# A change to a kernel

A Trainium2 kernel in raw Bass. Each change is traced through the code before it is run; then its result is given, and at the end why.

## The inputs

The reference program's inputs, by name, type and shape:

~~~text
L0_attn_hidden_states: float32 [2, 1024, 256]
L0_attn_Wq: float32 [2048, 256]
L0_attn_Wk: float32 [512, 256]
L0_attn_Wv: float32 [512, 256]
L0_attn_Wo: float32 [256, 2048]
L0_ffn_gate_w: float32 [64, 256]
L0_ffn_w_gate_up: float32 [64, 352, 256]
L0_ffn_w_down: float32 [64, 256, 176]
L0_ffn_ws_gate_up: float32 [704, 256]
L0_ffn_ws_down: float32 [256, 352]
~~~

## The kernel

This version passes the check below. Parts that the changes do not touch are left out, as marked.

~~~python
from contextlib import ExitStack
import numpy as np
import concourse.bass as bass
from concourse import mybir
F32 = mybir.dt.float32
F32R = mybir.dt.float32r
BF16 = mybir.dt.bfloat16
I32 = mybir.dt.int32
U32 = mybir.dt.uint32
ALU = mybir.AluOpType
ACT = mybir.ActivationFunctionType
AX = mybir.AxisListType
P = 128
B, S, H = 2, 1024, 256
# ... lines 15 to 19 left out
TILES = T // P
BT = S // P
WCOLS = (GROUP + 2) * HD
EPS_LN = 1e-5
E, TOPK, FFN = 64, 6, 176
SHARED = 2
WAYS = TOPK
# ... lines 27 to 33 left out
MAX_BLOCKS = T * TOPK // BLK + E - 1
# ... lines 35 to 39 left out
GT = 4
GROUPS = TILES // GT
EARLY = BT
LATE = TILES - EARLY
NORMED = EARLY + 4
# ... lines 45 to 66 left out
SPLIT_W = [-16, 16]
SPLIT_WO = [2, 34]
TURNED_V_ROUNDS = ROUNDS
EXCHANGED_ROUNDS = 3
EARLY_DVE = {(1, 55): [(0, "stats", 0), (0, "stats", 1)], (1, 57): [(0, "stats", 2)], (1, 58): [(0, "stats", 3)],
             (1, 59): [(0, "moments", 0), (0, "moments", 1)], (1, 61): [(0, "inverse", 0)], (1, 62): [(0, "norm", 0)],
             (1, 63): [(0, "norm", 1), (0, "norm", 2)], (2, 3): [(0, "norm", 3)], (2, 7): [(1, "stats", 0)],
             (2, 11): [(1, "stats", 1)], (2, 15): [(1, "stats", 2)], (2, 18): [(1, "stats", 3)],
             (2, 19): [(1, "moments", 0), (1, "moments", 1)], (2, 21): [(0, "top", 0)], (2, 22): [(0, "top", 1)],
# ... lines 76 to 101 stand in the diff
                                               + [2 * STEPS + 55 + 2 * f for f in range(SENDS // 2 - 2)]
                                               + [3 * STEPS + 41 + 2 * f for f in range(GT)]
                                               + [3 * STEPS + 48 + f for f in range(SENDS // 2 - GT)])}
def early_at(schedule, k, n):
    for way_in in ((k, n), (k - 1, n + STEPS), (k + 1, n - STEPS)):
        if way_in in schedule:
            return schedule[way_in]
    return None
def fill_of(f):
# ... lines 111 to 114 left out
def early_bank(k, n):
    for kind, uses in (("turn", EARLY_TURN), ("logits", EARLY_LOGITS), ("place", EARLY_PLACE)):
        if early_at(uses, k, n) is not None and not (kind != "place" and beside_scores(n)):
            return kind, early_at(uses, k, n)
# ... lines 119 to 128 left out
def score_cols(n):
    at_col, spans = score_spans(n)
    return slice(at_col, at_col + spans[-1][1])
# ... lines 132 to 142 left out
def fill_at(n):
    for kind, positions in FILLS.items():
        if at(positions, n) is not None:
# ... lines 146 to 149 left out
def runs(i, per, first, last):
    return i is not None and not (first and i < per) and not (last and i >= per)
# ... lines 152 to 160 left out
def attention(nc, dram, resid, consts):
    with ExitStack() as ctx:
        def sb(name, shape, dt=F32):
            return ctx.enter_context(nc.sbuf_tensor(name, shape, dt))
        def sem(name):
            return ctx.enter_context(nc.semaphore(name))
        def pair_of(name, shape, dt):
            return [sb(f"{name}{i}", shape, dt) for i in range(2)]
        x_raw = sb("x_raw", [P, HK, HALF])
# ... lines 170 to 178 left out
        turned = pair_of("turned", [P, HALF], F32)
        pt_hi, pt_lo = pair_of("pt_hi", [P, BT, 2 * P], F32R), pair_of("pt_lo", [P, BT, 2 * P], F32R)
        cos, sin = sb("cos", [P, S]), sb("sin", [P, S])
        probs = sb("probs", [P, 2, S])
        v_turning = sb("v_turning", [P, HALF])
        rows = sb("early_rows", [P, RING_ROWS, ROW])
        neg_max, row_sum, row_inv = sb("neg_max", [P, 4]), sb("row_sum", [P, 16]), sb("row_inv", [P, 16])
        empty = sb("empty", [P, ROW])
        ident_bf, causal = sb("ident_bf", [P, P], BF16), sb("causal", [P, P], BF16)
# ... lines 188 to 205 stand in the diff
        proj_ps = ctx.enter_context(nc.psum_tensor("proj_ps", [P, 512], F32))
        tables_in, resid_in = sem("tables_in"), sem("resid_in")
        x_in, w_in, wo_in, empty_out = sem("x_in"), sem("w_in"), sem("wo_in"), [sem(f"empty_out{g}") for g in range(GROUPS)]
        consts_made, const_step = sem("consts_made"), sem("const_step")
        x_hi_made, x_split = sem("x_hi_made"), sem("x_split")
        w_hi_made, w_split = sem("w_hi_made"), sem("w_split")
        wo_hi_made, wo_split = sem("wo_hi_made"), sem("wo_split")
        filled = {kind: sem(f"filled_{kind}") for kind in ("rope", "T", "V", "O")}
# ... lines 214 to 216 left out
        v_hi_made, v_split, resid_added = sem("v_hi_made"), sem("v_split"), sem("resid_added")
        scored, max_made, exped, inv_made = sem("scored"), sem("max_made"), sem("exped"), sem("inv_made")
        transposed, pt_hi_made, pt_split = sem("transposed"), sem("pt_hi_made"), sem("pt_split")
        o_summed, o_hi_made, o_split = sem("o_summed"), sem("o_hi_made"), sem("o_split")
        early_consts, gate_in = sem("early_consts"), sem("early_gate_in")
        stats_made, moments_made, variance_made = sem("early_stats_made"), sem("early_moments_made"), sem("early_variance_made")
        deviation_made, inv_dev_made, normed = sem("early_deviation_made"), sem("early_inv_dev_made"), sem("early_normed")
        turned_x, xt_made, logits_made, logits_taken = sem("early_turned"), sem("early_xt_made"), sem("early_logits_made"), sem("early_logits_taken")
# ... lines 225 to 231 stand in the diff
            return len(FILLS[kind])
        def w_cols(kind, i):
            head = {"K": GROUP, "V": GROUP + 1, "T": GROUP + 1}.get(kind, i % GROUP)
            return slice(head * HD, (head + 1) * HD)
        def half(kind, i):
            return i // GROUP % 2 if kind == "Q" else i % 2
        def kv_of(kind, i):
            return i // (2 * GROUP) % 2 if kind == "Q" else i // 2 % 2
# ... lines 240 to 243 left out
        def turned_into(kind, i):
            if kind == "K":
                cols = slice(half(kind, i) * HALF, (half(kind, i) + 1) * HALF)
# ... lines 247 to 253 left out
        def lower_parts(eng, ops, k, n, first, last):
            i = x_part(k, n, first, last)
            if i is not None:
                cols = slice(i % 2 * HALF, (i % 2 + 1) * HALF)
# ... lines 258 to 268 left out
        def _(sp):
            sp.dma_start(cos[:], dram["cos"]).then_inc(tables_in, 16)
            sp.dma_start(sin[:], dram["sin"]).then_inc(tables_in, 16)
            def body(k, first, last):
                def kv_at(i):
                    return (k + i // SPLITS) % (NKV // KV_ROUND) * KV_ROUND + i % SPLITS
                for step in range(FIRST, FIRST + STEPS):
                    n = step + LOAD_AHEAD
                    i = x_part(k, n, first, last)
                    if i is not None:
# ... lines 279 to 290 left out
                    if first and step == FIRST + STEPS - 1:
                        sp.dma_start(resid[:], dram["x"].rearrange("(i p) c -> p i c", p=P)).then_inc(resid_in, 16)
# ... lines 293 to 301 left out
                    if not first and step % EMPTY_EVERY == 0:
                        c = (k * STEPS + step) // EMPTY_EVERY + -FIRST // EMPTY_EVERY
                        sp.wait_ge(scored, now(k, STEPS, step - 8))
                        sp.dma_start(dram["empty"][c], empty[0:AREAS, :].unsqueeze(1).broadcast_to([AREAS, EMPTY_ROWS, ROW])).then_inc(empty_out[c * GROUPS // EMPTY_DMAS], 16)
# ... lines 306 to 312 left out
        def _(pool):
# ... lines 314 to 336 left out
            pool.iota(expert_ids[:], [[1, E]], base=0, channel_multiplier=0,
# ... lines 338 to 343 left out
            pool.iota(goes_with[:, :, :, 0], [[P * WAYS, EARLY], [1, WAYS]], base=0, channel_multiplier=WAYS,
                      allow_small_or_imprecise_dtypes=True).then_inc(early_consts, 1)
            pool.wait_ge(early_consts, 7)
            pool.wait_ge(tables_in, 32)
            def send(f):
                g, t, way = fill_of(f)
                pool.wait_ge(rows_filled, f + 1)
                pool.wait_ge(slots_made, g * TOPK + way + 1)
                pool.wait_ge(empty_out[g], 16 * EMPTY_DMAS // GROUPS)
                pool.indirect_dma_start(
                    out=dram["rows"], out_offset=bass.IndirectOffsetOnAxis(ap=slots_int[:, t, way:way + 1], axis=0),
# ... lines 355 to 360 stand in the diff
                    if use and use[0] in "KQ" and runs(use[1], per(use[0]), first, last):
                        r = rope_of(*use)
                        hi, lo = turned_into(*use)
                        pool.wait_ge(turn_hi_made, now(k, len(ROPES), r + 1))
                        nc.gpsimd.tensor_tensor(lo, turned[r % 2][:], hi.bitcast(F32), ALU.subtract).then_inc(turn_split, 1)
                        made["split"] += 1
                    use = fill_at(n - 1)
                    if use and use[0] in "KQ" and runs(use[1], per(use[0]), first, last):
                        r = rope_of(*use)
                        pos = slice(half(*use) * HALF, (half(*use) + 1) * HALF)
                        pool.wait_ge(proj_taken, now(k, len(ROPES), r + 1))
                        if exchanged(k, *use):
# ... lines 373 to 381 left out
                            nc.gpsimd.tensor_tensor(turned[r % 2][0:64], taken[r % 2][64:128], cos[64:128, pos], ALU.mult).then_inc(cos_made, 1)
                            pool.wait_ge(cos_made, 2 * now(k, len(ROPES), r) + 1)
                            nc.gpsimd.tensor_tensor(turned[r % 2][64:128], taken[r % 2][0:64], cos[0:64, pos], ALU.mult).then_inc(cos_made, 1)
                            pool.wait_ge(cos_made, 2 * now(k, len(ROPES), r + 1))
                        else:
                            pool.wait_ge(turn_split, now(k, len(ROPES), r - 1))
                            nc.gpsimd.tensor_tensor(turned[r % 2][:], taken[r % 2][:], cos[:, pos], ALU.mult).then_inc(cos_made, 2)
                            pool.wait_ge(cos_made, 2 * now(k, len(ROPES), r + 1))
                        made["turn"] += 1
                        pool.wait_ge(sin_made, now(k, len(ROPES), r + 1))
                        nc.gpsimd.tensor_tensor(turned[r % 2][:], turned[r % 2][:], turn_sin[r % 2][:],
                                                ALU.add).then_inc(turn_made, 1)
                    if not first:
                        lower_parts(pool, nc.gpsimd, k, n, first, last)
                        made["x"] += x_part(k, n, first, last) is not None
                        for name, positions in (("w", SPLIT_W), ("wo", SPLIT_WO)):
# ... lines 398 to 403 stand in the diff
        @block.scalar
        def _(act):
            act.sem_inc(x_hi_made, SPLITS)
            act.sem_inc(w_hi_made, SPLITS)
            act.sem_inc(wo_hi_made, SPLITS)
            act.sem_inc(proj_taken, len(ROPES))
            act.sem_inc(turn_hi_made, len(ROPES))
            act.sem_inc(v_hi_made, per("V"))
            act.sem_inc(v_taken, per("T"))
# ... lines 413 to 415 left out
            def body(k, first, last):
                for n in range(FIRST, FIRST + STEPS):
# ... lines 418 to 466 left out
                    if i is not None:
# ... lines 468 to 480 left out
                    g = early_at(EARLY_DEVIATION, k, n)
                    if g is not None:
                        tiles = slice(GT * g, GT * (g + 1))
                        act.wait_ge(variance_made, g + 1)
                        nc.scalar.activation(deviation[:, tiles], deviation[:, tiles], ACT.Sqrt).then_inc(deviation_made, 1)
                    turn = early_at(EARLY_TURN, k, n - 1)
                    if turn is not None:
# ... lines 488 to 491 left out
                        if g > 0:
                            act.wait_ge(slots_made, TOPK * g)
                        nc.scalar.activation(xt[:, :, 2 * h * P:2 * (h + 1) * P].rearrange("p k (i t) -> p k i t", i=2),
                                             turn_bank(n - 1).rearrange("p (i k t) -> p k i t", k=HK, i=2), ACT.Copy).then_inc(xt_made, 1)
                    g = early_at(EARLY_LOGITS, k, n - 1)
                    if g is not None:
                        act.wait_ge(logits_made, g + 1)
                        nc.scalar.activation(logits, turn_bank(n - 1)[:, 0:GT * E].rearrange("p (i e) -> p i e", e=E),
                                             ACT.Copy).then_inc(logits_taken, 1)
                    g = early_at(EARLY_EXP, k, n)
                    if g is not None:
                        act.wait_ge(shifted_made, g + 1)
                        nc.scalar.activation(logits, logits, ACT.Exp)
                        nc.scalar.activation(exp_top[:], exp_top[:], ACT.Exp).then_inc(exps_made, 1)
                    if k * STEPS + n in EARLY_FILL:
                        f = EARLY_FILL[k * STEPS + n]
                        g, t, way = fill_of(f)
                        act.wait_ge(weights_made, g + 1)
# ... lines 510 to 512 left out
                        nc.scalar.activation(rows[:, f % RING_ROWS, 0:H], resid[:, t, :], ACT.Copy)
# ... lines 514 to 517 left out
        def _(dve):
# ... lines 519 to 527 left out
            def then(ins):
                steps[0] += 1
                ins.then_inc(early_step, 1)
                dve.wait_ge(early_step, steps[0])
            def route(k, n):
                g = early_at(EARLY_PLACE, k, n - 1)
                if g is not None:
                    dve.wait_ge(placed, g + 1)
                    if g > 0:
                        dve.wait_ge(base_moved, g)
                        dve.wait_ge(slots_made, TOPK * g)
                    dve.tensor_tensor(slot_of, proj_ps[:, 0:GT * E].rearrange("p (i e) -> p i e", e=E),
                                      base[:].unsqueeze(1).broadcast_to([P, GT, E]), ALU.add).then_inc(slot_of_made, 1)
                    dve.wait_ge(slot_of_made, g + 1)
                    dve.tensor_tensor(base[:], proj_ps[:, GT * E:(GT + 1) * E], base[:], ALU.add).then_inc(base_moved, 1)
                for g, part, i in early_at(EARLY_DVE, k, n) or []:
                    route_part(g, part, i)
            def route_part(g, part, i):
# ... lines 546 to 557 stand in the diff
                if part == "inverse":
                    dve.wait_ge(deviation_made, g + 1)
                    dve.reciprocal(inv_dev[:, tiles], deviation[:, tiles]).then_inc(inv_dev_made, 1)
                if part == "norm":
                    t = GT * g + i
                    dve.wait_ge(inv_dev_made, g + 1)
                    dve.tensor_scalar(resid[:, t, :], resid[:, t, :], moments[:, t, 0:1], inv_dev[:, t:t + 1],
                                      ALU.subtract, ALU.mult).then_inc(normed, 1)
                if part == "top":
                    dve.wait_ge(logits_taken, g + 1)
                    for t in (2 * i, 2 * i + 1):
                        dve.max(top[:, t, :], logits[:, t, :]).then_inc(top_made, 1)
                if part == "ids":
                    dve.wait_ge(top_made, GT * (g + 1))
                    for t in (2 * i, 2 * i + 1):
                        dve.max_index(top_at[:, t, :], top[:, t, :], logits[:, t, :]).then_inc(ids_made, 1)
                if part == "mask":
                    if i == 0:
                        dve.wait_ge(ids_made, GT * (g + 1))
# ... lines 577 to 586 stand in the diff
                    dve.tensor_tensor(logits, logits, top[:, :, 0:1].broadcast_to([P, GT, E]), ALU.subtract)
                    dve.tensor_tensor(exp_top[:], top[:, :, 0:TOPK], top[:, :, 0:1].broadcast_to([P, GT, TOPK]),
                                      ALU.subtract).then_inc(shifted_made, 1)
                if part == "weigh" and i == 0:
                    dve.wait_ge(exps_made, g + 1)
                    dve.tensor_reduce(sum_all[:], logits, AX.X, ALU.add)
                    then(dve.tensor_reduce(sum_top[:], exp_top[:], AX.X, ALU.add))
                if part == "weigh" and i == 1:
                    then(dve.scalar_tensor_tensor(out=sum_top[:], in0=sum_all[:], scalar=EPS_TOPK, in1=sum_top[:],
                                                  op0=ALU.mult, op1=ALU.add))
                    then(dve.reciprocal(sum_top[:], sum_top[:]))
# ... lines 598 to 612 stand in the diff
                dve.wait_ge(proj_taken, now(k, len(ROPES), r + 1))
                dve.wait_ge(turn_made, now(k, len(ROPES), r - 1))
                if exchanged(k, kind, i):
                    nc.vector.tensor_tensor(turn_sin[r % 2][:], taken[r % 2][:], sin[:, pos], ALU.mult).then_inc(sin_made, 1)
                else:
                    nc.vector.tensor_tensor(turn_sin[r % 2][0:64], taken[r % 2][64:128], sin[64:128, pos], ALU.mult)
                    nc.vector.tensor_tensor(turn_sin[r % 2][64:128], taken[r % 2][0:64], sin[0:64, pos],
                                            ALU.mult).then_inc(sin_made, 1)
            def body(k, first, last):
                for n in range(FIRST, FIRST + STEPS):
                    m = n - 3
                    if runs(m, STEPS, first, last):
                        for i, (a, z) in enumerate(chunks(m)):
                            c = chunks_before(m) + i
                            part = (slice(None), slice(a, z), slice(P * (m % 2), P * (m % 2) + P))
                            dve.wait_ge(pt_hi_made, now(k, CHUNKS, c + 1))
                            nc.vector.tensor_tensor(pt_lo[m // 2 % 2][part],
                                                    pt_ps[c % 2][:, 0:P * (z - a)].rearrange("p (k q) -> p k q", q=P),
                                                    pt_hi[m // 2 % 2][part].bitcast(F32), ALU.subtract).then_inc(pt_split, 1)
                    j = (n - 6) // 2
                    if n % 2 == 0 and runs(j, PAIRS, first, last):
                        part = (slice(None), slice(256 * (j % 2), 256 * (j % 2) + 256))
                        dve.wait_ge(o_hi_made, now(k, PAIRS, j + 1))
                        nc.vector.tensor_tensor(o_lo[j // 2 % 2][part], o_ps[:, 0:256], o_hi[j // 2 % 2][part].bitcast(F32),
# ... lines 637 to 641 left out
                    if n % 4 == 1 and runs(q, QUADS, first, last):
                        dve.wait_ge(exped, now(k, STEPS, 4 * q + 4))
                        cols = slice(q % 4 * 4, q % 4 * 4 + 4)
                        nc.vector.reciprocal(row_inv[:, cols], row_sum[:, cols]).then_inc(inv_made, 1)
                    use = fill_at(n - 1)
                    if use and use[0] == "O" and runs(use[1], per("O"), first, last):
# ... lines 648 to 650 left out
                        for t in range(2):
                            tile = 4 * (i // 8 % 2) + 2 * (i % 2) + t
                            col = 4 * (i // 2 % 4) + 2 * (i % 2) + t
                            row = resid[:].rearrange("p i c -> p (i c)")[:, bass.ds(k // (NKV // KV_ROUND) * (BT * H) + tile * H, H)]
                            ins = nc.vector.scalar_tensor_tensor(out=row, in0=proj_ps[:, t * H:(t + 1) * H],
                                                                 scalar=row_inv[:, col:col + 1], in1=row,
                                                                 op0=ALU.mult, op1=ALU.add)
# ... lines 658 to 666 left out
                    if runs(n, STEPS, first, last):
                        dve.wait_ge(scored, now(k, STEPS, n + 1))
                        nc.vector.tensor_reduce(neg_max[:, n % 4:n % 4 + 1], scores_ps[n % 2][:, score_cols(n)],
                                                AX.X, ALU.max, negate=True).then_inc(max_made, 1)
# ... lines 671 to 677 left out
        def _(pe):
# ... lines 679 to 691 left out
            def body(k, first, last):
                def bank_free(n):
# ... lines 694 to 706 left out
                    elif use[0] == "logits":
# ... lines 708 to 718 left out
                def fill(n, kind, i):
                    bank_free(n)
                    u = kv_of(kind, i)
                    if kind == "O":
# ... lines 723 to 727 left out
                        for t in range(2):
                            tok = slice((a * 2 + t) * P, (a * 2 + t + 1) * P)
# ... lines 730 to 744 left out
                    if kind == "V":
                        for t in range(4):
                            tok = slice((4 * half(kind, i) + t) * P, (4 * half(kind, i) + t + 1) * P)
# ... lines 748 to 752 left out
                    tok = slice(half(kind, i) * HALF, (half(kind, i) + 1) * HALF)
# ... lines 754 to 757 left out
                for n in range(FIRST, FIRST + STEPS):
                    if runs(n, STEPS, first, last):
# ... lines 760 to 766 left out
                        qt = (slice(None), slice(P * (n % 4), P * (n % 4) + P))
                        at_col, spans = score_spans(n)
                        for c0, c1 in spans:
                            keys = slice(c0, c1)
# ... lines 771 to 789 left out
                    if runs(j, PAIRS, first, last):
# ... lines 791 to 796 left out
                        for t in (range(count // 2) if n % 2 == 0 else range(count // 2, count)):
                            q0 = P if t == count - 1 else 0
                            qs = slice(q0, 2 * P)
# ... lines 800 to 806 left out
                    turn = early_at(EARLY_TURN, k, n)
                    if turn is not None:
# ... lines 809 to 812 left out
                        for t in range(2):
                            for c in range(HK):
                                mm = nc.tensor.transpose(turn_bank(n)[:, (t * HK + c) * P:(t * HK + c + 1) * P],
                                                         resid[:, GT * g + 2 * h + t, c * P:(c + 1) * P], ident[:])
                        mm.then_inc(turned_x, 1)
                    g = early_at(EARLY_LOGITS, k, n)
                    if g is not None:
# ... lines 820 to 828 left out
                    g = early_at(EARLY_PLACE, k, n)
                    if g is not None:
                        bank_free(n)
                        pe.wait_ge(mask_made, g + 1)
                        pe.wait_ge(early_consts, 7)
                        for t in range(GT):
                            out = proj_ps[:, t * E:(t + 1) * E]
                            nc.tensor.matmul(out, before[:], mask[:, t, :], start=True, stop=(t == 0))
                            for u in range(t):
                                nc.tensor.matmul(out, ones[:], mask[:, u, :], start=False, stop=(u == t - 1))
                        for t in range(GT):
                            mm = nc.tensor.matmul(proj_ps[:, GT * E:(GT + 1) * E], ones[:], mask[:, t, :],
# ... lines 841 to 845 left out
def feed_forward(nc, dram, resid, consts, out):
    with ExitStack() as ctx:
        def sb(name, shape, dt=F32):
            return ctx.enter_context(nc.sbuf_tensor(name, shape, dt))
        def sem(name):
            return ctx.enter_context(nc.semaphore(name))
        ident = consts["ident"]
        before, ones, base = consts["before"], consts["ones"], consts["base"]
        expert_ids, gate = consts["expert_ids"], consts["gate"]
# ... lines 855 to 860 left out
        exp_top = sb("exp_top", [P, LATE, TOPK])
        sum_all, sum_top = sb("sum_all", [P, LATE]), sb("sum_top", [P, LATE])
        chosen = sb("chosen", [P, TOPK, LATE, E], BF16)
        mask = sb("mask", [P, 2, LATE, E], BF16)
        area = sb("area", [P, E])
        counts, counts_int = sb("counts", [P, E]), sb("counts_int", [P, E], I32)
        blocks, blocks_to = sb("blocks", [P, E]), sb("blocks_to", [P, E])
        one_row = sb("one_row", [P, E])
        slot_of = sb("slot_of", [P, LATE, E])
        late_product = sb("product", [P, LATE, E])
        slots, slots_int = sb("slots", [P, LATE, TOPK]), sb("slots_int", [P, LATE, TOPK], I32)
# ... lines 872 to 874 left out
        started, owner, owner_int = sb("started", [P, E]), sb("owner", [P, 1]), sb("owner_int", [P, 1], I32)
        passed, owner_start = sb("passed", [P, E]), sb("owner_start", [P, 1])
        row_block, row_block_int = sb("row_block", [P, 1]), sb("row_block_int", [P, 1], I32)
        block_triples, block_triples_int = sb("triples", [P, 1]), sb("triples_int", [P, 1], I32)
# ... lines 879 to 894 left out
        moments_made, late_deviation_made, late_normed = sem("moments_made"), sem("late_deviation_made"), sem("late_normed")
        xt_turned, xt_made, logits_made = sem("xt_turned"), sem("xt_made"), sem("logits_made")
        shifted_made, exps_made = sem("shifted_made"), sem("exps_made")
        mask_made, places_made = sem("mask_made"), sem("places_made")
        slots_made, table_made = sem("slots_made"), sem("table_made")
# ... lines 900 to 912 left out
        def in_space(at_col, middle, width):
            cols = [slice(at_col + i * middle * width, at_col + (i + 1) * middle * width) for i in range(3)]
# ... lines 915 to 918 left out
        y_sb, dest, weight = in_space(6 * 2 * BLK, SUB, H), three("dest", [P, SUB], I32), three("weight", [P, SUB])
# ... lines 920 to 923 left out
        stats, moments = sb("stats2", [P, TILES, 6]), sb("moments2", [P, TILES, 2])
# ... lines 925 to 945 left out
        def triples_of(eng):
            eng.wait_ge(table_in, 16)
            return eng.value_load(table[0:1, 2 * P:2 * P + 1], min_val=T * TOPK // BLK // 3, max_val=(MAX_BLOCKS + 1) // 3)
        def block_of(i, u):
            return 3 * i + u, u % 3, i + u // 3 + 1
        def store(act, g):
            act.wait_ge(normed, closing[g].stop)
            tiles = slice(closing[g].start, closing[g].stop)
            act.dma_start(out_tiles[tiles].rearrange("i p c -> p i c"), resid[:, tiles, :]).then_inc(out_done, 16)
# ... lines 955 to 958 left out
        def late(g):
            return slice(g * GT, (g + 1) * GT)
# ... lines 961 to 963 left out
        def _(sp):
# ... lines 965 to 989 left out
            sp.wait_ge(sent, 16 * TOPK * LATE)
# ... lines 991 to 1005 left out
        def _(pool):
# ... lines 1007 to 1019 left out
            pool.iota(late_goes_with[:, :, :, 0], [[P * WAYS, LATE], [1, WAYS]], base=EARLY * P * WAYS, channel_multiplier=WAYS,
# ... lines 1021 to 1025 left out
            for i in (1, 3):
                pool.tensor_copy(rows[:, i, :, 0:H],
                                 resid[:, EARLY + i, :].unsqueeze(1).broadcast_to([P, WAYS, H])).then_inc(rows_filled_pool, 1)
            for g in range(LATE // GT):
                pool.wait_ge(rows_ready, g + 1)
                for j in range(TOPK):
                    pool.wait_ge(slots_made, g * TOPK + j + 1)
                    for i in range(g * GT, (g + 1) * GT):
                        pool.indirect_dma_start(
                            out=dram["rows"], out_offset=bass.IndirectOffsetOnAxis(ap=slots_int[:, i, j:j + 1], axis=0),
# ... lines 1036 to 1065 left out
            pool.wait_ge(sent, 16 * TOPK * LATE)
# ... lines 1067 to 1087 left out
            for t in range(TILES):
                pool.wait_ge(parts_in[t % RING], 16 * (t // RING + 1))
                pool.tensor_tensor(resid[:, t, :], resid[:, t, :], parts[t % RING][:, PE_WAYS, :],
                                   ALU.add).then_inc(pool_summed, 1)
        @block.scalar
        def _(act):
# ... lines 1094 to 1105 left out
            def fill_rows(i):
                act.activation(rows[:, i, :, 0:H], resid[:, EARLY + i, :].unsqueeze(1).broadcast_to([P, WAYS, H]),
# ... lines 1108 to 1119 left out
            act.wait_ge(moments_made, 1)
# ... lines 1121 to 1167 left out
            def weigh(i, u):
# ... lines 1169 to 1184 left out
            with act.Fori(0, triples) as i:
                for u in range(1, 4):
# ... lines 1187 to 1191 left out
                    weigh(i, u - 1)
            hidden_upper(triples, 0)
            weigh(triples, 0)
            for g in range(len(closing)):
                act.wait_ge(variance_made, g + 1)
                tiles = slice(closing[g].start, closing[g].stop)
                nc.scalar.activation(deviation[:, tiles], deviation[:, tiles], ACT.Sqrt).then_inc(deviation_made, 1)
                act.wait_ge(scales_made, g + 1)
                for t in closing[g]:
                    nc.scalar.activation(resid[:, t, :], resid[:, t, :], ACT.Identity, scale=inv_dev[:, t:t + 1],
# ... lines 1202 to 1204 left out
        def _(dve):
# ... lines 1206 to 1212 left out
            def then(ins):
                steps[0] += 1
                ins.then_inc(dve_step, 1)
                dve.wait_ge(dve_step, steps[0])
            dve.sem_inc(shared_hidden_made, 3)
            dve.sem_inc(shared_added, 3)
            def shared_hide(n):
                dve.wait_ge(shared_silu_made, done(n))
                dve.wait_ge(shared_downed, done(n // 2, 2))
                dve.tensor_tensor(shared_hidden[n % 4][:], shared_silu[n % 2][:, 0, :], shared_gate_up_ps[n % 2][:, BLK:2 * BLK], ALU.mult)
                at = n % SHARED * UP_AT
                dve.tensor_tensor(shared_tails[n // 2 % 2][at:at + TAIL], shared_silu[n % 2][0:TAIL, 1, :],
                                  tail_of(n)[UP_AT:UP_AT + TAIL, 0:BLK], ALU.mult).then_inc(shared_hidden_made, 1)
            def shared_add(chunk):
                dve.wait_ge(shared_downed, done(chunk))
                tok = resid[:].rearrange("p i c -> p (i c)")[:, chunk * (2 * H):(chunk + 1) * (2 * H)]
                dve.tensor_tensor(tok, shared_y_ps[chunk % 2], tok, ALU.add).then_inc(shared_added, 1)
            def moments_of(g):
                for i in range(g * GT, (g + 1) * GT):
                    ins = dve.bn_stats(late_stats[:, i, :], resid[:, EARLY + i, :])
                then(ins)
                for i in range(g * GT, (g + 1) * GT):
                    ins = dve.bn_aggr(late_moments[:, i, :], late_stats[:, i, :])
                then(ins)
                dve.tensor_scalar(late_deviation[:, late(g)], late_moments[:, late(g), 1], EPS_LN, None,
                                  ALU.add).then_inc(moments_made, 1)
            def norms(g):
                dve.wait_ge(late_deviation_made, 1)
                then(dve.reciprocal(late_inv_dev[:, late(g)], late_deviation[:, late(g)]))
                for i in range(g * GT, (g + 1) * GT):
                    dve.tensor_scalar(resid[:, EARLY + i, :], resid[:, EARLY + i, :], late_moments[:, i, 0:1], late_inv_dev[:, i:i + 1],
                                      ALU.subtract, ALU.mult).then_inc(late_normed, 1)
            def logits_of(i):
                return logits_ps[i // GT][:, i % GT * E:(i % GT + 1) * E]
            def tops(g):
# ... lines 1248 to 1251 left out
                dve.tensor_tensor(shifted[:, late(g)], logits_ps[g][:, 0:GT * E].rearrange("p (i e) -> p i e", e=E),
                                  top[:, late(g), 0:1].broadcast_to([P, GT, E]), ALU.subtract)
                dve.tensor_tensor(exp_top[:, late(g)], top[:, late(g), 0:TOPK],
                                  top[:, late(g), 0:1].broadcast_to([P, GT, TOPK]), ALU.subtract).then_inc(shifted_made, 1)
# ... lines 1256 to 1261 left out
            def choices(g):
                for j in range(TOPK):
                    ins = dve.tensor_tensor(chosen[:, j, late(g)], expert_ids[:].unsqueeze(1).broadcast_to([P, GT, E]),
                                            top_id[:, late(g), j:j + 1].broadcast_to([P, GT, E]), ALU.is_equal)
                then(ins)
            def masks(g):
                then(dve.tensor_tensor(mask[:, 1, late(g)], chosen[:, 0, late(g)], chosen[:, 1, late(g)], ALU.add))
                for j in range(2, TOPK):
                    ins = dve.tensor_tensor(mask[:, j % 2, late(g)], mask[:, (j - 1) % 2, late(g)], chosen[:, j, late(g)], ALU.add)
                    then(ins)
                dve.sem_inc(mask_made, 1)
            def weights(g):
                dve.wait_ge(exps_made, 2 * (g + 1))
                dve.tensor_reduce(sum_all[:, late(g)], exp_all[:, late(g)], AX.X, ALU.add)
                then(dve.tensor_reduce(sum_top[:, late(g)], exp_top[:, late(g)], AX.X, ALU.add))
                then(dve.scalar_tensor_tensor(out=sum_top[:, late(g)], in0=sum_all[:, late(g)], scalar=EPS_TOPK,
                                              in1=sum_top[:, late(g)], op0=ALU.mult, op1=ALU.add))
                then(dve.reciprocal(sum_top[:, late(g)], sum_top[:, late(g)]))
                then(dve.tensor_tensor(late_goes_with[:, late(g), 0:TOPK, 1], exp_top[:, late(g)],
                                       sum_top[:, late(g)].unsqueeze(2).broadcast_to([P, GT, TOPK]), ALU.mult))
# ... lines 1282 to 1285 left out
            def places(g):
                dve.wait_ge(places_made, g + 1)
                then(dve.tensor_tensor(slot_of[:, late(g)], places_ps[g].rearrange("p (i e) -> p i e", e=E),
                                       base[:].unsqueeze(1).broadcast_to([P, GT, E]), ALU.add))
            def slot(g, j):
                then(dve.tensor_tensor(late_product[:, late(g)], chosen[:, j, late(g)], slot_of[:, late(g)], ALU.mult))
                then(dve.tensor_reduce(slots[:, late(g), j], late_product[:, late(g)], AX.X, ALU.add))
                dve.tensor_copy(slots_int[:, late(g), j], slots[:, late(g), j]).then_inc(slots_made, 1)
            def table_chain():
                then(dve.tensor_tensor(base[:], base[:], area[:], ALU.subtract))
                then(dve.scalar_tensor_tensor(out=counts[:], in0=counts_ps[:, 0:E], scalar=float(BLK - 1), in1=base[:],
                                              op0=ALU.add, op1=ALU.add))
                then(dve.tensor_copy(counts_int[:], counts[:]))
                then(dve.tensor_scalar(counts_int[:], counts_int[:], BLK.bit_length() - 1, None, ALU.logical_shift_right))
                then(dve.tensor_copy(blocks[:], counts_int[:]))
                then(dve.tensor_tensor_scan(blocks_to[:], one_row[:], blocks[:], 0.0, ALU.mult, ALU.add))
                then(dve.tensor_tensor(started[:], blocks_to[:], blocks[:], ALU.subtract))
                then(dve.tensor_scalar(passed[:], started[:], block_id[:], None, ALU.is_le))
                dve.tensor_reduce(owner[:], passed[:], AX.X, ALU.add)
                then(dve.tensor_tensor(started[:], started[:], passed[:], ALU.mult))
                then(dve.tensor_reduce(owner_start[:], started[:], AX.X, ALU.max))
                then(dve.tensor_scalar(owner[:], owner[:], 1.0, None, ALU.subtract))
                dve.tensor_copy(owner_int[:], owner[:])
                then(dve.scalar_tensor_tensor(out=row_block[:], in0=owner[:], scalar=float(CAP // BLK), in1=block_id[:],
                                              op0=ALU.mult, op1=ALU.add))
                then(dve.tensor_tensor(row_block[:], row_block[:], owner_start[:], ALU.subtract))
                then(dve.tensor_copy(row_block_int[:], row_block[:]))
                then(dve.tensor_scalar(block_triples[:], blocks_to[:, E - 1:E], 171.0, 171.0, ALU.mult, ALU.add))
# ... lines 1314 to 1327 left out
            slot(0, 0)
            notes(0)
            slot(0, 1)
            shared_hide(1)
            ids(1)
            slot(0, 2)
# ... lines 1334 to 1336 left out
            slot(0, 3)
            slot(0, 4)
# ... lines 1339 to 1341 left out
            slot(0, 5)
            places(1)
            notes(1)
            slot(1, 0)
            shared_hide(4)
            slot(1, 1)
            shared_hide(5)
            shared_add(1)
            slot(1, 2)
            slot(1, 3)
            shared_hide(6)
            slot(1, 4)
            slot(1, 5)
# ... lines 1355 to 1371 left out
            def note(i, u):
# ... lines 1373 to 1375 left out
                dve.tensor_reduce(goes_with[buf][:], x_in[buf][:, :, H:ROW].unsqueeze(3), AX.X, ALU.max).then_inc(noted, 1)
# ... lines 1377 to 1381 left out
            def hide(i, u):
# ... lines 1383 to 1385 left out
                dve.tensor_tensor(hidden[buf][:, 0, :], silu[buf][:, 0, :], gate_up_ps[buf][:, BLK:2 * BLK], ALU.mult)
                dve.tensor_tensor(hidden[buf][0:TAIL, 1, :], silu[buf][0:TAIL, 1, :], tail_ps[buf][UP_AT:UP_AT + TAIL, 0:BLK],
                                  ALU.mult).then_inc(hidden_made, 1)
# ... lines 1389 to 1419 left out
            def scales(g):
                tiles = slice(closing[g].start, closing[g].stop)
                dve.wait_ge(deviation_made, g + 1)
                then(dve.reciprocal(inv_dev[:, tiles], deviation[:, tiles]))
                dve.scalar_tensor_tensor(out=shift[:, tiles], in0=moments[:, tiles, 0], scalar=-1.0, in1=inv_dev[:, tiles],
                                         op0=ALU.mult, op1=ALU.mult).then_inc(scales_made, 1)
            for t in range(TILES):
                dve.wait_ge(parts_in[t % RING], 16 * (t // RING + 1))
                dve.wait_ge(pool_summed, t + 1)
                dve.tensor_tensor(resid[:, t, :], resid[:, t, :], parts[t % RING][:, PE_WAYS + 1, :],
                                  ALU.add).then_inc(parts_used, 1)
                dve.wait_ge(parts_used, t + 1)
                dve.wait_ge(summed, t + 1)
                dve.tensor_tensor(resid[:, t, :], resid[:, t, :], gate_up_ps[t % 3][:, 0:H], ALU.add).then_inc(sum_taken, 1)
                dve.wait_ge(sum_taken, t + 1)
                then(dve.bn_stats(stats[:, t, :], resid[:, t, :]))
                then(dve.bn_aggr(moments[:, t, :], stats[:, t, :]))
                g = next(g for g in range(len(closing)) if t in closing[g])
                if t == closing[g][-1]:
                    tiles = slice(closing[g].start, closing[g].stop)
                    dve.tensor_scalar(deviation[:, tiles], moments[:, tiles, 1], EPS_LN, None, ALU.add).then_inc(variance_made, 1)
# ... lines 1441 to 1444 left out
        def _(pe):
# ... lines 1446 to 1450 left out
            def late_turn(j):
                if j >= NORMED // 2:
                    pe.wait_ge(late_normed, 2 * j - NORMED + 2)
                if turned_at(j) >= 2:
                    pe.wait_ge(xt_made, turned_at(j) - 1)
                for i in range(2):
                    for k in range(HK):
                        mm = nc.tensor.transpose(xt_ps[turned_at(j) % 2][:, (i * HK + k) * P:(i * HK + k + 1) * P],
                                                 resid[:, 2 * j + i, k * P:(k + 1) * P], ident[:])
# ... lines 1460 to 1470 left out
            def shared_down(chunk):
# ... lines 1472 to 1475 left out
                for t in range(SUB):
                    tok = slice(t * P, (t + 1) * P)
# ... lines 1478 to 1482 left out
            def logits(g):
                for i in range(g * GT, (g + 1) * GT):
                    pe.wait_ge(xt_made, turned_at((EARLY + i) // 2) + 1)
                    tok = slice((EARLY + i) * P, (EARLY + i + 1) * P)
# ... lines 1487 to 1490 left out
            picks = mask[:, (TOPK - 1) % 2]
            def places(g):
                pe.wait_ge(shared_hidden_made, done(g))
                pe.wait_ge(mask_made, g + 1)
# ... lines 1495 to 1506 left out
            logits(0)
# ... lines 1508 to 1511 left out
            logits(1)
# ... lines 1513 to 1547 left out
            def down(i, u):
# ... lines 1549 to 1552 left out
                for s in range(SUB):
                    tok, y = slice(s * P, (s + 1) * P), y_ps[:, s * H:(s + 1) * H]
# ... lines 1555 to 1588 left out
def build(nc, dram, out):
    with ExitStack() as ctx:
        resid = ctx.enter_context(nc.sbuf_tensor("resid", [P, TILES, H], F32))
        consts = {"ident": ctx.enter_context(nc.sbuf_tensor("ident", [P, P], F32)),
                  "table": ctx.enter_context(nc.sbuf_tensor("table", [1, 2 * P + 1], I32)),
                  "before": ctx.enter_context(nc.sbuf_tensor("before", [P, P], BF16)),
                  "ones": ctx.enter_context(nc.sbuf_tensor("ones", [P, P], BF16)),
                  "base": ctx.enter_context(nc.sbuf_tensor("base", [P, E], F32)),
                  "expert_ids": ctx.enter_context(nc.sbuf_tensor("expert_ids", [P, E], F32)),
                  "gate": ctx.enter_context(nc.sbuf_tensor("gate", [P, HK, E], F32)),
                  "w_raw": ctx.enter_context(nc.sbuf_tensor("w_raw", [P, HK, WCOLS], F32)),
                  "wo_raw": ctx.enter_context(nc.sbuf_tensor("wo_raw", [P, GROUP, H], F32)),
                  "shared_in": ctx.enter_context(nc.semaphore("shared_in"))}
        attention(nc, dram, resid, consts)
        feed_forward(nc, dram, resid, consts, out)
def kernel(**inputs):
# ... lines 1605 to 1637 left out
    dram["table"] = nc.dram_tensor("table_dram", (2 * P + 1, 1), I32, kind="Internal").ap()
# ... lines 1639 to 1643 left out
~~~

## The check

Each version is built for the chip and then run in the instruction-level simulator with its race detector on. The run must end, and the outputs must be finite and agree with the reference within bounds. A version can fail by a data race, a semaphore race, a deadlock, NaN or inf, wrong values, a read of memory that it has not written, or a refusal by the build. The simulator fills memory that was never written with NaN and refuses most reads of bytes that still belong to an earlier tile.

## Change 1, to the kernel above

~~~diff
--- before.py
+++ after.py
@@ -76,26 +76,22 @@
              (2, 23): [(0, "ids", 0), (0, "ids", 1)], (2, 25): [(0, "mask", 0)], (2, 26): [(0, "mask", 1)],
              (2, 27): [(0, "mask", 2), (0, "mask", 3)], (2, 29): [(0, "mask", 4)], (2, 30): [(0, "mask", 5)],
              (2, 31): [(0, "shift", 0), (1, "inverse", 0)], (2, 35): [(0, "weigh", 0)], (2, 39): [(0, "weigh", 1)],
-             (2, 43): [(0, "slot", 0)], (2, 47): [(0, "slot", 1)], (2, 50): [(0, "slot", 2)],
-             (2, 51): [(0, "slot", 3), (0, "slot", 4)], (2, 53): [(0, "slot", 5)], (2, 54): [(0, "slot", 6)],
-             (2, 55): [(0, "slot", 7), (0, "slot", 8)], (2, 57): [(0, "slot", 9)], (2, 58): [(0, "slot", 10)],
-             (2, 59): [(0, "slot", 11), (1, "norm", 0)], (2, 61): [(1, "norm", 1)], (2, 62): [(1, "norm", 2)],
+             (2, 59): [(1, "norm", 0)], (2, 61): [(1, "norm", 1)], (2, 62): [(1, "norm", 2)],
              (2, 63): [(1, "norm", 3)], (3, 18): [(1, "top", 0)], (3, 19): [(1, "top", 1), (1, "ids", 0)],
              (3, 21): [(1, "ids", 1)], (3, 22): [(1, "mask", 0)], (3, 23): [(1, "mask", 1), (1, "mask", 2)],
              (3, 25): [(1, "mask", 3)], (3, 26): [(1, "mask", 4)], (3, 27): [(1, "mask", 5), (1, "shift", 0)],
-             (3, 29): [(1, "weigh", 0)], (3, 30): [(1, "weigh", 1)], (3, 35): [(1, "slot", 0)],
-             (3, 39): [(1, "slot", 1)], (3, 43): [(1, "slot", 2)], (3, 47): [(1, "slot", 3)],
-             (3, 50): [(1, "slot", 4)], (3, 51): [(1, "slot", 5), (1, "slot", 6)], (3, 53): [(1, "slot", 7)],
-             (3, 54): [(1, "slot", 8)], (3, 55): [(1, "slot", 9), (1, "slot", 10)], (3, 57): [(1, "slot", 11)],
-             (3, 58): [(2, "stats", 0), (2, "stats", 1)], (3, 59): [(2, "stats", 2), (2, "stats", 3)],
-             (3, 60): [(2, "moments", 0), (2, "moments", 1)], (3, 62): [(2, "inverse", 0)],
-             (3, 63): [(2, "norm", 0), (2, "norm", 1)], (3, 64): [(2, "norm", 2)], (3, 65): [(2, "norm", 3)]}
+             (3, 29): [(1, "weigh", 0)], (3, 30): [(1, "weigh", 1)], (3, 58): [(2, "stats", 0), (2, "stats", 1)],
+             (3, 59): [(2, "stats", 2), (2, "stats", 3)], (3, 60): [(2, "moments", 0), (2, "moments", 1)],
+             (3, 62): [(2, "inverse", 0)], (3, 63): [(2, "norm", 0), (2, "norm", 1)], (3, 64): [(2, "norm", 2)],
+             (3, 65): [(2, "norm", 3)]}
 EARLY_DEVIATION = {(1, 60): 0, (2, 20): 1, (3, 61): 2}
 EARLY_EXP = {(2, 32): 0, (3, 28): 1}
 EARLY_TURN = {(2, 3): (0, 0), (2, 9): (0, 1), (2, 63): (1, 0), (3, 3): (1, 1)}
 EARLY_LOGITS = {(2, 13): 0, (3, 13): 1}
 EARLY_PLACE = {(2, 31): 0, (3, 31): 1}
 BESIDE_COPIED = {(2, 17): (2, 1), (3, 17): (4, 2)}
+EARLY_SLOT = {(2, 48): (0, 0), (2, 50): (0, 1), (2, 52): (0, 2), (2, 54): (0, 3), (2, 56): (0, 4), (2, 58): (0, 5),
+              (3, 34): (1, 0), (3, 46): (1, 1), (3, 50): (1, 2), (3, 52): (1, 3), (3, 54): (1, 4), (3, 58): (1, 5)}
 RING_ROWS = 4
 SENDS = EARLY * WAYS
 EARLY_FILL = {step: f for f, step in enumerate([2 * STEPS + 50, 2 * STEPS + 51]
@@ -188,18 +184,21 @@
         ident = consts["ident"]
         before, ones, base = consts["before"], consts["ones"], consts["base"]
         expert_ids, gate = consts["expert_ids"], consts["gate"]
-        stats, moments = sb("early_stats", [P, NORMED, 6]), sb("early_moments", [P, NORMED, 2])
+        stats, moments = sb("early_stats", [P, GT, 6]), sb("early_moments", [P, NORMED, 2])
         deviation, inv_dev = sb("early_deviation", [P, NORMED]), sb("early_inv_dev", [P, NORMED])
-        mask, picked = sb("early_mask", [P, GT, E], BF16), sb("early_picked", [P, GT, E], BF16)
+        mask, chosen_first = sb("early_mask", [P, GT, E], BF16), sb("early_chosen", [P, 2, GT, E], BF16)
         top, top_at = sb("early_top", [P, GT, 8]), sb("early_top_at", [P, GT, 8], U32)
         top_ids, exp_top = [sb(f"early_top_id{g}", [P, GT, 8]) for g in range(2)], sb("early_exp_top", [P, GT, TOPK])
         sum_all, sum_top = sb("early_sum_all", [P, GT]), sb("early_sum_top", [P, GT])
         goes_with = sb("early_goes_with", [P, EARLY, WAYS, 2])
-        slots, slots_int = sb("early_slots", [P, GT, TOPK]), sb("early_slots_int", [P, EARLY, TOPK], I32)
+        slots_int = sb("early_slots_int", [P, EARLY, TOPK], I32)
         x_raw_flat = x_raw[:].rearrange("p k t -> p (k t)")
         xt = x_raw_flat[:, 0:HK * GT * P].rearrange("p (k t) -> p k t", k=HK)
         logits = x_raw_flat[:, 0:GT * E].rearrange("p (i e) -> p i e", e=E)
         slot_of = x_raw_flat[:, GT * E:2 * GT * E].rearrange("p (i e) -> p i e", e=E)
+        at_slot = logits
+        chosen_last = x_raw_flat[:, 2 * GT * E:4 * GT * E].bitcast(BF16).rearrange("p (j i e) -> p j i e", j=TOPK - 2, e=E)
+        chosen = [chosen_first[:, j] for j in range(2)] + [chosen_last[:, j] for j in range(TOPK - 2)]
         scores_ps = [ctx.enter_context(nc.psum_tensor(f"scores{i}", [P, S], F32)) for i in range(2)]
         pt_ps = [ctx.enter_context(nc.psum_tensor(f"pt{i}", [P, 512], F32)) for i in range(2)]
         o_ps = ctx.enter_context(nc.psum_tensor("o_ps", [P, 512], F32))
@@ -225,7 +224,7 @@
         top_made, ids_made, mask_made = sem("early_top_made"), sem("early_ids_made"), sem("early_mask_made")
         shifted_made, exps_made, weights_made = sem("early_shifted_made"), sem("early_exps_made"), sem("early_weights_made")
         placed, slot_of_made, base_moved = sem("early_placed"), sem("early_slot_of_made"), sem("early_base_moved")
-        slots_made, early_step = sem("early_slots_made"), sem("early_step")
+        slots_made, early_step, slot_step = sem("early_slots_made"), sem("early_step"), sem("early_slot_step")
         rows_filled, rows_sent = sem("early_rows_filled"), [sem(f"early_rows_sent{b}") for b in range(RING_ROWS)]
         block = ctx.enter_context(nc.Block())
         def per(kind):
@@ -355,6 +354,20 @@
                     in_=rows[:, f % RING_ROWS, :], in_offset=None, bounds_check=ROWS - 1,
                     oob_is_err=False).then_inc(rows_sent[f % RING_ROWS], 16)
                 made[f % RING_ROWS] += 1
+            def slot(g, j):
+                tiles = slice(GT * g, GT * (g + 1))
+                pool.wait_ge(mask_made, g + 1)
+                pool.wait_ge(slot_of_made, g + 1)
+                pool.wait_ge(weights_made, g + 1)
+                done_steps = E.bit_length() * (g * TOPK + j)
+                pool.tensor_tensor(at_slot, chosen[j], slot_of, ALU.mult).then_inc(slot_step, 1)
+                pool.wait_ge(slot_step, done_steps + 1)
+                for halving in range(E.bit_length() - 1):
+                    some = E >> (halving + 1)
+                    pool.tensor_tensor(at_slot[:, :, 0:some], at_slot[:, :, 0:some], at_slot[:, :, some:2 * some],
+                                       ALU.add).then_inc(slot_step, 1)
+                    pool.wait_ge(slot_step, done_steps + 2 + halving)
+                pool.tensor_copy(slots_int[:, tiles, j], at_slot[:, :, 0]).then_inc(slots_made, 1)
             def body(k, first, last):
                 for n in range(FIRST, FIRST + STEPS):
                     use = fill_at(n - 3)
@@ -398,6 +411,8 @@
                             made[name] += runs(at(positions, n), SPLITS, first, last)
                     if k * STEPS + n - 1 in EARLY_FILL:
                         send(EARLY_FILL[k * STEPS + n - 1])
+                    if early_at(EARLY_SLOT, k, n) is not None:
+                        slot(*early_at(EARLY_SLOT, k, n))
             run_rounds(pool, body)
             for b in range(RING_ROWS):
                 pool.wait_ge(rows_sent[b], 16 * SENDS // RING_ROWS)
@@ -546,12 +561,14 @@
                 tiles = slice(GT * g, GT * (g + 1))
                 if part == "stats":
                     t = GT * g + i
+                    if g > 0:
+                        dve.wait_ge(moments_made, GT * g)
                     dve.wait_ge(resid_added, now(1 if g < 2 else 3, per("O"), per("O") * (g % 2 + 3) // 4))
-                    dve.bn_stats(stats[:, t, :], resid[:, t, :]).then_inc(stats_made, 1)
+                    dve.bn_stats(stats[:, i, :], resid[:, t, :]).then_inc(stats_made, 1)
                 if part == "moments":
                     dve.wait_ge(stats_made, GT * (g + 1))
                     for t in range(GT * g + 2 * i, GT * g + 2 * i + 2):
-                        dve.bn_aggr(moments[:, t, :], stats[:, t, :]).then_inc(moments_made, 1)
+                        dve.bn_aggr(moments[:, t, :], stats[:, t - GT * g, :]).then_inc(moments_made, 1)
                     if i == 1:
                         dve.wait_ge(moments_made, GT * (g + 1))
                         dve.tensor_scalar(deviation[:, tiles], moments[:, tiles, 1], EPS_LN, None, ALU.add).then_inc(variance_made, 1)
@@ -577,10 +594,11 @@
                         then(dve.tensor_copy(top_ids[g][:], top_at[:]))
                         if g > 0:
                             dve.wait_ge(placed, g)
-                    then(dve.tensor_tensor(picked[:] if i > 0 else mask[:], expert_ids[:].unsqueeze(1).broadcast_to([P, GT, E]),
+                            dve.wait_ge(slots_made, TOPK * g)
+                    then(dve.tensor_tensor(chosen[i], expert_ids[:].unsqueeze(1).broadcast_to([P, GT, E]),
                                            top_ids[g][:, :, i:i + 1].broadcast_to([P, GT, E]), ALU.is_equal))
                     if i > 0:
-                        then(dve.tensor_tensor(mask[:], mask[:], picked[:], ALU.add))
+                        then(dve.tensor_tensor(mask[:], chosen[0] if i == 1 else mask[:], chosen[i], ALU.add))
                     if i == TOPK - 1:
                         dve.sem_inc(mask_made, 1)
                 if part == "shift":
@@ -598,15 +616,6 @@
                     dve.wait_ge(early_consts, 7)
                     dve.tensor_tensor(goes_with[:, tiles, :, 1], exp_top[:],
                                       sum_top[:].unsqueeze(2).broadcast_to([P, GT, TOPK]), ALU.mult).then_inc(weights_made, 1)
-                if part == "slot":
-                    j = i // 2
-                    if i % 2 == 0:
-                        then(dve.tensor_tensor(logits, expert_ids[:].unsqueeze(1).broadcast_to([P, GT, E]),
-                                               top_ids[g][:, :, j:j + 1].broadcast_to([P, GT, E]), ALU.is_equal))
-                        then(dve.tensor_tensor(logits, logits, slot_of, ALU.mult))
-                    else:
-                        then(dve.tensor_reduce(slots[:, :, j], logits, AX.X, ALU.add))
-                        dve.tensor_copy(slots_int[:, tiles, j], slots[:, :, j]).then_inc(slots_made, 1)
             def turn_by_sine(k, kind, i):
                 r = rope_of(kind, i)
                 pos = slice(half(kind, i) * HALF, (half(kind, i) + 1) * HALF)
~~~

### Trace

1. The diff, hunk by hunk.
 - Schedules: the "slot" parts leave `EARLY_DVE`; `EARLY_SLOT` is added, (2,48)…(2,58) and (3,34)…(3,58), twelve entries.
 - Buffers: `stats` shrinks from NORMED to GT; `picked` becomes `chosen_first` [P,2,GT,E]; `slots` goes; `at_slot = logits`; `chosen_last` is a BF16 view of x_raw columns 512 to 1024.
 - Semaphore `slot_step` is added.
 - Pool gains `slot(g, j)`, called at the end of a step.
 - DVE stats and moments index by `i` and `t - GT*g`, with a new wait on `moments_made`.
 - The DVE mask part writes `chosen[i]` and waits `slots_made` for g > 0.
 - The DVE "slot" branch is removed.

2. View arithmetic. x_raw is [P, HK, HALF] with xt of HK·GT·P = 2·4·128 = 1024 columns. logits takes 0–255, slot_of 256–511, and chosen_last 512–1023: 512 fp32 are 1024 bf16 = 4·4·64. The list `chosen` has 2 + 4 = 6 entries for TOPK = 6. Shapes agree at [P,4,64]. SBUF per partition: stats −192 B, picked to chosen_first +512 B, slots −96 B, so about +224 B. Growth is small.

3. Does chosen_last overwrite xt while PE still reads it? In group 0, PE reads xt for logits at (2,13) and signals `logits_made`; ACT copies after `act.wait_ge(logits_made, g + 1)` and signals `logits_taken`; DVE "top" waits that, and mask parts 2–5 come later in DVE's order. The chain orders the write behind the read. The old contents of columns 512–1023 were xt, dead by then.

4. Does the next xt write destroy chosen_last before Pool has used it? ACT for g = 1 carries `act.wait_ge(slots_made, TOPK * g)`, that is 6. The sixth increment is on Pool's copy for j = 5, issued after its multiplications were waited for through `slot_step`. The x loads into x_raw are in left-out lines, but xt already fills all 1024 columns at (2,3) to (2,13) and again from (2,63), with slot_of kept between in the old code; a part load of x spans both `k` rows. No printed line puts a load in between.

5. Pool's slot by numbers. `E.bit_length()` is 7. Slot 0: multiplication brings slot_step to 1, waited as 0+1. Halvings 0..5 use some = 32,16,8,4,2,1; waits are 2..7. Slot (0,5): done_steps = 35, waits 36 to 42. Slot (1,5): 77, waits 78 to 84. Seven increments per slot match. Input and output of each halving coincide at the same elements, and the second input is disjoint. The one-hot product leaves one nonzero, so sums are exact. bf16 times fp32 in SBUF suits GpSimd; no operand is in PSUM.

6. Are Pool's inputs ready and ordered? `mask_made` follows the last `then`, so all chosen planes are complete. `slot_of_made` covers slot_of. `weights_made` comes after the sum over logits was consumed and after ACT's Exp, so logits may be overwritten. For g = 0 these occur at steps 30, 32 and 39, before 48; for g = 1 at 27, 32 and 30, before 34. DVE overwrites slot_of for g = 1 only after `slots_made` 6.

7. Can Pool wait on itself? send(f) needs `slots_made` g·6+way+1, from Pool itself. Group 1 fills are at 41,43,45,47, then 48 onwards, and sends one step later. fill_of is left out. If the tile varies fastest: f0–3 need way 0 (slot at 34; send at 42); f4 sends at 49 and needs way 1 (slot at 46); f8 at 53 needs way 2 (50); f12 at 57 needs way 3 (52); f16 at 61 needs way 4 (54); f20 at 65 needs way 5 (58). All hold. If the way varied fastest, f1 at 44 would need slot (1,1) at 46 and hang. The removed table settles it: way 0 finished at (3,39) ahead of fill 41, way 1 at 47 ahead of fill 48, way 2 at 51 ahead of 52, which fits tile-fastest. Group 0 sends at 51, 52, 56 and 58 need way 0, and f4 at 60 needs way 1: slots run 48 to 58.

8. Cross-engine cycles? ACT's wait for 6 is at step 64, Pool's last slot at 58 needs only DVE results of step 39 and earlier. DVE's mask wait for g = 1 at (3,22) also lies after. `rows_filled` waits look to ACT steps one earlier. No cycle is visible.

9. What guards at_slot between consecutive slots? The copy `pool.tensor_copy(slots_int[:, tiles, j], at_slot[:, :, 0])` raises slots_made, and the next `pool.tensor_tensor(at_slot, chosen[j], slot_of, ALU.mult)` waits on mask_made, slot_of_made, weights_made, none of which covers that copy. Is this write after read a race? Both instructions are on Pool, each partition handled by the same core. The Trainium skill's GPSIMD page says that a core starts instruction N+1 as soon as it finishes its share of N, and warns only of reads of partitions another core wrote. Here the partitions match one to one, so the read is ahead of the write. The intervening rope work, where present, adds waits on later Pool instructions, but the fill table is left out. A detector stricter than the engine's order would flag this pair; elsewhere the kernel does wait on such pairs (`turn_split`, `slot_of_made`), so a doubt remains.

10. DVE stats reuse. Group 1 writes stats[:, 0..3] after `moments_made` ≥ 4, raised by the four bn_aggr of group 0; group 2 waits for 8, issued at (2,19). bn_aggr for t = 8 reads index 0, written by bn_stats under stats_made ≥ 12. Increments come earlier in DVE's own order, so no hang.

11. chosen reuse by group 1. `dve.wait_ge(slots_made, TOPK * g)` at i = 0 precedes all six writes. For mask, i = 1 adds chosen[0] and chosen[1] and writes mask whole, before any read; the earlier `placed` wait protects PE's read of group 0's mask. PE reads after mask_made. slots_int has a reader only in the sends, each behind slots_made.

12. Weighing. Counts, lifetimes, values and schedules hold. The riskiest new access is Pool's rewriting of at_slot after the unwaited copy, closed by per-core order on matching partitions; the race detector's view of that is the chief way to lose, as B. The forecast is a pass.

Verdict before the run: it passes the check (chance of passing: 74 in 100).

### Result

The version failed with a data race.

~~~text
RaceCondition: Single-core race (core 0)
WRITE(x_raw) without proper synchronization with prior op READ(x_raw) which is Pool instruction #271, but this WRITE is only synchronized with Pool instructions through #270.
Prior Instruction I-1493 :  PL TensorCopy wait:S[early_slot_step]>=7 out=[dt.int32@early_slots_int_set:[[48, 128], [6, 4]]] in=[dt.float32@x_raw_set:[[1024, 128], [64, 4]]]  update:S[early_slots_made]++1
Current Instruction I-1499 :  PL TensorTensor wait:S[early_weights_made]>=1 out=[dt.float32@x_raw_set:[[1024, 128], [1, 256]]] in=[dt.bfloat16@early_chosen_set+256:[[512, 128], [1, 256]], dt.float32@x_raw_set+256:[[1024, 128], [1, 256]]] op=AluOpType.mult  update:S[early_slot_step]++1
~~~

## Trying a fix

Step 9: I-1493, Pool #271, is slot (0,0)'s copy after `slot_step` 7. I-1499 is slot (0,1)'s multiplication, whose wait on `weights_made` orders Pool only through #270. Pool must wait for the copy's own `slots_made` count before `at_slot` is rewritten.

~~~diff
--- before.py
+++ after.py
@@ -369,4 +369,5 @@
                     pool.wait_ge(slot_step, done_steps + 2 + halving)
                 pool.tensor_copy(slots_int[:, tiles, j], at_slot[:, :, 0]).then_inc(slots_made, 1)
+                pool.wait_ge(slots_made, g * TOPK + j + 1)
             def body(k, first, last):
                 for n in range(FIRST, FIRST + STEPS):
~~~

The copies raise `slots_made` to 1 through 12, exactly the twelve new waits, so each next multiplication follows the read. Each wait needs only a copy already issued, so it adds no deadlock and no space. Group 1's increments also follow the six that ACT and DVE wait for. The remaining risk is a later fault hidden by this one, above all in the left-out `x_raw` loads or the fill order. Chance of passing: 87 in 100.

The patched version passed the check.

The pass confirms that waiting for the copy's own count closes this race; the patched version was not run on a chip. The try's "whose wait on `weights_made` orders Pool only through #270" is wrong: DVE raises that semaphore, and the order through #270 comes from `slot_step` >= 7. All of Pool's later work now waits for each copy; a wait before the multiplication would hold back less.

## Why change 1 failed

The deciding rule is the message's: a write to `x_raw` must be synchronized with the earlier Pool read of it. The old DVE reduction of `logits` sat in `then`, and its copy read `slots[:, :, j]`.

On a chip, both operands start at partition 0, so each core rewrites only what it read itself. The Trainium skill (GPSIMD page) has a core start instruction N+1 on finishing its share of N, which keeps this pair in order: likely only the checker objects; not run.

The trace in hindsight. Step 9 found the pair and the missing cover, then ruled "so the read is ahead of the write" from the per-core order on the GPSIMD page. That order speaks for the chip; the check is the simulator's race detector, and the forecast counted on it to accept Pool program order, which nothing printed shows and which step 9 itself doubted.

The printed code pointed the other way. The same function waits on `slot_step` after the multiplication and after every halving, although those Pool instructions also share partitions; the DVE code wraps many dependent pairs in `then`. The copy was the one instruction of `slot` left without a wait, and the patched version passes with that wait added. Step 12 named the pair the riskiest access and still forecast a pass.

The figures recount: +224 B, 7 increments per slot, 84 at the end. Step 4's remark about a load of x rests on left-out lines but played no part. Step 7's "settles it" is too strong: `fill_of` is left out, and the removed table, whose slots DVE made, only suggests the order of the fills.

To carry over. When a helper on one Pool queue reuses a scratch buffer per call, check that the next call's first write to it is ordered, by a wait, a chain of waits or an explicit drain, after the completion of its last reader; this race detector does not take Pool program order as that order, even on matching partitions.
